# A change to a kernel

A Trainium2 kernel in raw Bass. Each change is traced through the code before it is run; then its result is given, and at the end why.

## The inputs

From the reference program:

~~~python
kernel_name = 'mk_adaln_ffn_d1_seqx_r8_f92179'
_drawn_inputs = setup_inputs
def setup_inputs(seed: int=0):
    np.random.seed(seed)
    _w = jnp.asarray
    def _rec_inputs():
        import jax
        import jax.numpy as jnp
        _rk = jax.random.key(seed)
        x = 7.22e-05 + 1 * jax.random.normal(jax.random.fold_in(_rk, 1), (16, 128, 256), jnp.float32)
        _lenS = 128 - jax.random.randint(jax.random.fold_in(_rk, 7), (16,), 0, max(1, 128 // 4) + 1, jnp.int32)
        _lenS2 = 128 - jax.random.randint(jax.random.fold_in(_rk, 8), (16,), 0, max(1, 128 // 4) + 1, jnp.int32)
        cond_2048 = jax.random.bernoulli(jax.random.fold_in(_rk, 11), 0.5063, (16, 256)).astype(jnp.float32)
        return (x, cond_2048)
    x, cond_2048 = _rec_inputs()
    def _L0_cond_setup():
        import jax, jax.numpy as jnp
        import numpy as np
        NH = 8
        NEG = -1e+30
        key = jax.random.key(seed)
        k1, k2, k3, k4 = jax.random.split(key, 4)
        B, D, T = (4, 128, 256)
        x = jax.random.normal(k1, (B, D, T), dtype=jnp.float32)
        mask = jax.random.randint(k2, (B, T), 0, 2).astype(jnp.float32)
        lim = float(np.sqrt(6.0 / (D + D)))
        Wq = jax.random.uniform(k3, (D, D), dtype=jnp.float32, minval=-lim, maxval=lim)
        Wo = jax.random.uniform(k4, (D, D), dtype=jnp.float32, minval=-lim, maxval=lim)
        return {'x': x, 'mask': mask, 'Wq': Wq, 'Wo': Wo}
    _L0_cond_all = _L0_cond_setup()
    _L0_cond_in = {k: v for k, v in _L0_cond_all.items() if k in ('Wq', 'Wo')}
    del _L0_cond_all
    def _L0_ffn_setup():
        import jax, jax.numpy as jnp
        import numpy as np
        B, S, H, I, E = (2, 256, 256, 176, 8)
        TOP_K = 2
        key = jax.random.key(seed)
        k0, k1, k2, k3, k4 = jax.random.split(key, 5)
        scale = float(np.sqrt(2.0 / (H + I)))
        return {'hidden_states': jax.random.normal(k0, (B, S, H), dtype=jnp.float32), 'router_w': jax.random.normal(k1, (E, H), dtype=jnp.float32) * H ** (-0.5), 'gate_w': jax.random.normal(k2, (E, I, H), dtype=jnp.float32) * scale, 'up_w': jax.random.normal(k3, (E, I, H), dtype=jnp.float32) * scale, 'down_w': jax.random.normal(k4, (E, H, I), dtype=jnp.float32) * scale}
    _L0_ffn_all = _L0_ffn_setup()
    _L0_ffn_in = {k: v for k, v in _L0_ffn_all.items() if k in ('router_w', 'gate_w', 'up_w', 'down_w')}
    del _L0_ffn_all
    return {'x': x, 'cond_2048': cond_2048, 'L0_cond_Wq': _L0_cond_in['Wq'], 'L0_cond_Wo': _L0_cond_in['Wo'], 'L0_ffn_router_w': _L0_ffn_in['router_w'], 'L0_ffn_gate_w': _L0_ffn_in['gate_w'], 'L0_ffn_up_w': _L0_ffn_in['up_w'], 'L0_ffn_down_w': _L0_ffn_in['down_w']}
def setup_inputs(seed=0):
    import zlib
    import numpy as np
    out = dict(_drawn_inputs(seed))
    spreads = {}
    factors = {}
    for name, (base, spread) in spreads.items():
        noise = np.random.default_rng([zlib.crc32(name.encode()), seed]).standard_normal(out[name].shape)
        drawn = base * np.exp(spread * noise) if base else spread * noise
        out[name] = jnp.asarray(drawn.astype(out[name].dtype))
    for name, factor in factors.items():
        out[name] = (out[name] * factor).astype(out[name].dtype)
    return out
~~~

## The kernel

This version passes the check below. Parts that the changes do not touch are left out, as marked.

~~~python
from contextlib import ExitStack
import numpy as np
import concourse.bass as bass
from concourse import mybir
F32 = mybir.dt.float32
BF16 = mybir.dt.bfloat16
I32 = mybir.dt.int32
U32 = mybir.dt.uint32
ALU = mybir.AluOpType
ACT = mybir.ActivationFunctionType
AX = mybir.AxisListType
P = 128
NEG = -1e30
NH = 8
DK = P // NH
RING = 3
SRING = 6
LEFT = [0, 1, 2, 0, 1, 0]
RIGHT = [0, 0, 0, 1, 1, 2]
LEFT_RUNS = [(0, 0, 3), (3, 0, 2), (5, 0, 1)]
RIGHT_RUNS = [(0, 0, -3), (3, 1, -2), (5, 2, 1)]
ROW_MASK = len(LEFT) * DK
ROW_MAX = ROW_MASK + 1
ROWS1 = ROW_MASK + 1
ROWS2 = ROW_MAX + 2
STACK_DMAS = len(LEFT_RUNS) + len(RIGHT_RUNS) + 1
def adaln_ffn(nc, x, cond, wqT, woT, routerT, guT, dnT, out):
    B, D, T = x.shape
    E = routerT.shape[1]
    I2 = guT.shape[2]
    I = I2 // 2
    IR = I - P
    NT = T // P
    VC = 2 * DK
    HG = P // VC
    TOK = B * D
    SLOT_TILES = TOK // P + E - 1
    NS = SLOT_TILES
    assert D == P and NT == 2 and B == 16
    ctx = ExitStack()
    with ctx:
        def sb(name, shape, dt=F32):
            return ctx.enter_context(nc.sbuf_tensor(name, shape, dt))
        def sem(name):
            return ctx.enter_context(nc.semaphore(name))
        def sems(name, n):
            return [sem(f"{name}{i}") for i in range(n)]
        bank = [ctx.enter_context(nc.psum_tensor(f"bank{i}", [P, 512], F32)) for i in range(8)]
        parts_dram = [nc.dram_tensor(f"parts_dram{r}", [2, 3, P, T], BF16, kind="Internal").ap() for r in range(RING)]
        mask_dram = nc.dram_tensor("mask_dram", [B, 2, NH, T], BF16, kind="Internal").ap()
        rows_dram = nc.dram_tensor("rows_dram", [TOK, 2 * T], F32, kind="Internal").ap()
        ident = sb("ident", [P, P])
        ident_b = sb("ident_b", [P, P], BF16)
        before = sb("before", [P, P], BF16)
        ones_b = sb("ones_b", [P, P], BF16)
        iota_p = sb("iota_p", [P, 1])
        iota_col = sb("iota_col", [P, P])
        iota_col_b = sb("iota_col_b", [P, P], BF16)
        iota_e = sb("iota_e", [P, B, E])
        iota_b = sb("iota_b", [P, B, NS], BF16)
        iota_s = sb("iota_s", [P, B, NS])
        fill = sb("fill", [P, E, B])
        tile_e = sb("tile_e", [1, NS, E])
        wq_sb = sb("wq_sb", [P, P])
        wo_sb = sb("wo_sb", [P, P])
        rt_sb = sb("rt_sb", [P, NT, E])
        gu_sb = sb("gu_sb", [P, NT, E, I2])
        dn_sb = sb("dn_sb", [P, E, T])
        dn2_sb = sb("dn2_sb", [IR, E, T])
        cond_sb = sb("cond_sb", [B, T])
        mask2 = sb("mask2", [B, 2, T], BF16)
        cond_all = sb("cond_all", [P, B, T])
        x_sb = sb("x_sb", [P, B, T])
        q_sb = sb("q_sb", [P, RING, T])
        rest = sb("rest", [P, T])
# ... lines 76 to 93 left out
        first = sb("first", [P, B])
# ... lines 95 to 124 left out
        gotT = sb("gotT", [P, 2, NT, P])
        silu = sb("silu", [P, 2, I])
        act_sb = sb("act_sb", [P, 2, I])
        actT = sb("actT", [P, 2, NT, P])
        y_sb = [sb(f"y_sb{r}", [P, T]) for r in range(SRING)]
        consts_made = sem("consts_made")
        iotas_made = sem("iotas_made")
        rows_made = sem("rows_made")
        cond_in = sem("cond_in")
        cond_all_in = sem("cond_all_in")
        weights_in = sem("weights_in")
        router_in = sem("router_in")
        experts_in = sem("experts_in")
        x_first_in = sem("x_first_in")
        x_rest_in = sem("x_rest_in")
        bias_made = sem("bias_made")
        mask_out = sem("mask_out")
        x_out = sem("x_out")
        q_done = sem("q_done")
        q_copied = sem("q_copied")
        parts_step = sem("parts_step")
        parts_made = sem("parts_made")
        parts_out = sems("parts_out", RING)
        stack_in = sems("stack_in", RING)
        vt_done = sem("vt_done")
        vt_copied = sem("vt_copied")
# ... lines 151 to 155 left out
        neg_copied = sem("neg_copied")
        max_in = sems("max_in", 2)
        s2_done = sem("s2_done")
        exp_done = sem("exp_done")
# ... lines 160 to 167 left out
        h_copied = sem("h_copied")
        h_out = sems("h_out", RING)
        hT_done = sem("hT_done")
        hT_copied = sem("hT_copied")
# ... lines 172 to 181 left out
        routed = sem("routed")
        got_in = sems("got_in", SRING)
        g_turned = sem("g_turned")
        g_copied = sem("g_copied")
# ... lines 186 to 191 left out
        y_done = sem("y_done")
        y_out = sems("y_out", SRING)
        class Step:
            def __init__(self, c, j, n, items, peeled):
                self.c, self.j, self.n, self.items, self.peeled = c, j, n, items, peeled
            def has(self, d):
                return not self.peeled or 0 <= self.c + d < self.items
            def first(self, d, k):
                return self.peeled and self.c + d < k
            def at(self, d, times=1, plus=0):
                if self.peeled:
                    return times * (self.c + d) + plus
                return self.j * (self.n * times) + (times * (self.c + d) + plus)
            def slot(self, d):
                return (self.c + d) % self.n
            def use(self, d, times=1, plus=0):
                k = times * ((self.c + d) // self.n) + plus
                return k if self.peeled else self.j * times + k
        def run_steps(eng, step, n, items, first, loops, last):
            for c in range(first):
                step(Step(c, 0, n, items, True))
            with eng.Fori(0, loops) as j:
                for u in range(n):
                    step(Step(first + u, j, n, items, False))
            for c in range(first + n * loops, last):
                step(Step(c, 0, n, items, True))
        def attention_steps(eng, step):
            run_steps(eng, step, RING, B, 2, 4, B + 2)
        def expert_steps(eng, step):
            run_steps(eng, step, SRING, NS, 4, 3, NS + 3)
        block = ctx.enter_context(nc.Block())
        @block.gpsimd
        def _(pool):
            g = nc.gpsimd
            n_waits = [0]
            def wait_step(semaphore, value):
                pool.wait_ge(semaphore, value)
                if not isinstance(value, int):
                    n_waits[0] += 1
                    g.tensor_tensor(idle[:, n_waits[0]:n_waits[0] + 1], one_e[0:1, 0:1], one_e[0:1, 0:1], ALU.add)
            g.memset(ident[:, :], 0.0).then_inc(consts_made, 1)
            g.memset(before[:, :], 1.0).then_inc(consts_made, 1)
            g.memset(ones_b[:, :], 1.0).then_inc(consts_made, 1)
            pool.wait_ge(consts_made, 3)
            g.affine_select(out=ident[:, :], in_=ident[:, :], compare_op=ALU.not_equal, fill=1.0, base=0,
                            pattern=[[-1, P]], channel_multiplier=1).then_inc(consts_made, 1)
            g.affine_select(out=before[:, :], in_=before[:, :], compare_op=ALU.is_gt, fill=0.0, base=0,
                            pattern=[[1, P]], channel_multiplier=-1).then_inc(consts_made, 1)
            pool.wait_ge(consts_made, 5)
            g.tensor_copy(ident_b[:, :], ident[:, :]).then_inc(consts_made, 1)
            g.memset(one_e[:, :], 1.0).then_inc(consts_made, 1)
            pool.wait_ge(consts_made, 7)
            pool.wait_ge(cond_all_in, 32)
            def make_parts(st, d):
                k, pt = st.slot(d), parts[:, st.slot(d)]
                wait_step(q_copied, st.at(d, 1, 1))
                if not st.first(d, RING):
                    wait_step(parts_out[k], st.use(d, 16))
                g.tensor_copy(pt[:, 0, 0, :], q_sb[:, k, :]).then_inc(parts_step, 1)
                wait_step(parts_step, st.at(d, 3, 1))
                g.tensor_tensor(rest[:, :], q_sb[:, k, :], pt[:, 0, 0, :], ALU.subtract).then_inc(parts_step, 1)
                wait_step(parts_step, st.at(d, 3, 2))
                g.tensor_copy(pt[:, 0, 1, :], rest[:, :]).then_inc(parts_step, 1)
                wait_step(parts_step, st.at(d, 3, 3))
                g.tensor_tensor(pt[:, 0, 2, :], rest[:, :], pt[:, 0, 1, :], ALU.subtract).then_inc(parts_made, 1)
                wait_step(parts_made, st.at(d, 4, 1))
                b = st.at(d)
                mask = cond_all[:, bass.ds(b, 1), :].rearrange("p o t -> p (o t)")
                for p in range(3):
                    g.tensor_tensor(pt[:, 1, p, :], pt[:, 0, p, :], mask, ALU.mult).then_inc(parts_made, 1)
            make_parts(Step(0, 0, RING, B, True), 0)
            make_parts(Step(1, 0, RING, B, True), 0)
            def step(st):
                if st.has(2):
                    make_parts(st, 2)
            attention_steps(pool, step)
            def iota(ap, pattern, base=0, per_partition=0):
                g.iota(ap, pattern, base=base, channel_multiplier=per_partition,
                       allow_small_or_imprecise_dtypes=True).then_inc(iotas_made, 1)
            iota(iota_p[:, :], [[0, 1]], 0, 1)
            iota(iota_col_b[:, :], [[1, P]])
            iota(iota_e[:, :, :], [[0, B], [1, E]], -E)
            iota(iota_b[:, :, :], [[1, B], [0, NS]])
            iota(iota_s[:, :, :], [[0, B], [1, NS]])
            iota(fill[:, :, :], [[0, E], [P, B]])
            iota(tile_e[:, :, :], [[1, NS], [0, E]])
            for k in range(RING):
                pool.wait_ge(h_out[k], 16 * len(range(k, B, RING)))
            pool.wait_ge(x_out, 16)
            pool.wait_ge(take_made, 1)
            out_rows = out.rearrange("b d t -> (b d) t")
            for n in range(NS + SRING):
                c, m = n % SRING, n - SRING
                if m >= 0:
                    pool.wait_ge(y_done, m + 1)
                    if m == 0:
                        pool.wait_ge(routed, 1)
                    g.indirect_dma_start(out_rows, bass.IndirectOffsetOnAxis(ap=put_i[:, m:m + 1], axis=0),
                                         y_sb[c][:, :], None, bounds_check=TOK - 1,
                                         oob_is_err=False).then_inc(y_out[c], 16)
                if n < NS:
                    g.indirect_dma_start(got[c][:, :], None, rows_dram[:, :],
                                         bass.IndirectOffsetOnAxis(ap=take_i[:, n:n + 1], axis=0)).then_inc(got_in[c], 16)
            for c in range(SRING):
                pool.wait_ge(y_out[c], 16 * len(range(c, NS, SRING)))
        @block.sync
        def _(sp):
            sp.dma_start(wq_sb[:, :], wqT).then_inc(weights_in, 16)
            sp.dma_start(x_sb[:, 0:2, :], x[0:2].rearrange("b d t -> d b t")).then_inc(x_first_in, 16)
            sp.dma_start(cond_sb[:, :], cond).then_inc(cond_in, 16)
            def load_cond(a, b):
                sp.dma_start(cond_all[:, a:b, :].rearrange("p b t -> p (b t)"),
                             cond[a:b, :].rearrange("(o b) t -> o (b t)", o=1).to_broadcast([P, (b - a) * T])).then_inc(cond_all_in, 16)
            load_cond(0, 2)
            sp.wait_ge(bias_made, 2)
            for side in range(2):
                sp.dma_start(mask_dram[:, side, :, :],
                             mask2[:, side:side + 1, :].to_broadcast([B, NH, T])).then_inc(mask_out, 16)
            load_cond(2, B)
            sp.dma_start(x_sb[:, 2:4, :], x[2:4].rearrange("b d t -> d b t")).then_inc(x_rest_in, 16)
            sp.dma_start(x_sb[:, 4:B, :], x[4:B].rearrange("b d t -> d b t")).then_inc(x_rest_in, 16)
            sp.dma_start(wo_sb[:, :], woT).then_inc(weights_in, 16)
            sp.dma_start(rt_sb[:, :, :], routerT.rearrange("(k p) e -> p k e", p=P)).then_inc(router_in, 16)
            def ready(st, *values):
                return values if st.peeled else [sp.snap(a) for a in values]
            def write_parts(st, d):
                k = st.slot(d)
                sp.wait_ge(parts_made, st.at(d, 4, 4))
                sp.dma_start(parts_dram[k].rearrange("s p r t -> r (s p) t"),
                             parts[:, k, :, :, :].rearrange("r s p t -> r (s p) t")).then_inc(parts_out[k], 16)
            def read_stack(st, d):
                k = st.slot(d)
                b, = ready(st, st.at(d))
                if not st.first(d, RING):
                    sp.wait_ge(s2_done, st.at(d - RING, NH, NH))
                sp.dma_start(stack[k][ROW_MASK:ROW_MASK + 1, :, :, :],
                             mask_dram[bass.ds(b, 1), :, :, :]).then_inc(stack_in[k], 16)
                sp.wait_ge(parts_out[k], st.use(d, 16, 16))
                for side, runs in enumerate((LEFT_RUNS, RIGHT_RUNS)):
                    for row, p, n in runs:
                        src = parts_dram[k][side, p:p + max(n, 1)].rearrange("p (k h) t -> p k (h t)", h=NH)
                        if n > 0:
                            src = src.rearrange("p k w -> (p k) w")
                        else:
                            src = src.to_broadcast([-n, DK, NH * T])
                        sp.dma_start(stack[k][row * DK:(row + abs(n)) * DK, side, :, :].rearrange("r h t -> r (h t)"),
                                     src).then_inc(stack_in[k], 16)
            def write_max(st, d, half):
                sp.wait_ge(neg_copied, st.at(d, 2, half + 1))
                n = NH // 2
                sp.dma_start(stack[st.slot(d)][ROW_MAX:ROW_MAX + 2, 1, half * n:half * n + n, :],
                             neg_rows[:, half, :]).then_inc(max_in[half], 16)
            write_parts(Step(0, 0, RING, B, True), 0)
            sp.wait_ge(mask_out, 32)
            sp.wait_ge(rows_made, RING)
            read_stack(Step(0, 0, RING, B, True), 0)
            write_parts(Step(1, 0, RING, B, True), 0)
            for k in range(NT):
                sp.dma_start(gu_sb[:, k, :, :], guT[:, k * P:(k + 1) * P, :].rearrange("e p i -> p e i")).then_inc(experts_in, 16)
            sp.dma_start(dn_sb[:, :, :], dnT[:, 0:P, :].rearrange("e i t -> i e t")).then_inc(experts_in, 16)
            sp.dma_start(dn2_sb[:, :, :], dnT[:, P:I, :].rearrange("e i t -> i e t")).then_inc(experts_in, 16)
            sp.dma_start(rows_dram[:, T:2 * T], x.rearrange("b d t -> (b d) t")).then_inc(x_out, 16)
            def step(st):
                if st.has(1):
                    read_stack(st, 1)
                if st.has(-1):
                    write_max(st, -1, 1)
                if st.has(2):
                    write_parts(st, 2)
                if st.has(-2):
                    t, copied = ready(st, st.at(-2, P), st.at(-2, 1, 1))
                    sp.wait_ge(h_copied, copied)
                    sp.dma_start(rows_dram[bass.ds(t, P), 0:T], h_sb[:, st.slot(-2), :]).then_inc(h_out[st.slot(-2)], 16)
                if st.has(0):
                    write_max(st, 0, 0)
            attention_steps(sp, step)
        @block.tensor
        def _(pe):
            t_ = nc.tensor
            def project_q(st, d):
                if st.first(d, 3):
                    pe.wait_ge(*((x_first_in, 16) if st.first(d, 2) else (x_rest_in, 32)))
                b = st.at(d)
                if not st.first(d, 1):
                    pe.wait_ge(q_copied, st.at(d))
                t_.matmul(bank[5][:, 0:T], wq_sb[:, :], x_sb[:, bass.ds(b, 1), :].rearrange("p o t -> p (o t)"), start=True, stop=True).then_inc(q_done, 1)
            def turn_values(st, d):
                pe.wait_ge(q_copied, st.at(d, 1, 1))
                if not st.first(d, 2):
                    pe.wait_ge(neg_copied, st.at(d - 2, 2, 2))
                elif not st.first(d, 1):
                    pe.wait_ge(vt_copied, 1)
                for k in range(NT):
                    mm = t_.transpose(bank[6][:, k * P:(k + 1) * P], q_sb[:, st.slot(d), k * P:(k + 1) * P], ident[:, :])
                mm.then_inc(vt_done, 1)
            def turn_max(st, d, half):
                pe.wait_ge(neg_made, st.at(d, 2, half + 1))
                last = d + (2 if half == 1 else 1)
                last = min(st.c + last, B) if st.peeled else st.at(last)
                pe.wait_ge(vt_copied, last if half == 1 else (min(st.c + d + 2, B) if st.peeled else st.at(d, 1, 2)))
                if half == 0 and not st.first(d, 1):
                    pe.wait_ge(neg_copied, st.at(d, 2))
                to = bank[6][:, :].bitcast(BF16)
                for q in range(NT):
                    mm = t_.transpose(to[0:NH, q * P:(q + 1) * P],
                                      neg_max[:, half, q, :, :].rearrange("p a h -> p (a h)"), ident_b[:, :])
                mm.then_inc(neg_turned, 1)
            def scores_for_max(st, h):
                k = st.slot(0)
                if h == 0:
                    pe.wait_ge(stack_in[k], st.use(0, 16 * STACK_DMAS, 16 * STACK_DMAS))
                if h >= 2 or not st.first(0, 1):
                    pe.wait_ge(max_done, st.at(0, NH, h - 1))
                for q in range(NT):
                    mm = t_.matmul(bank[h % 2][:, q * T:(q + 1) * T], stack[k][0:ROWS1, 1, h, q * P:(q + 1) * P],
                                   stack[k][0:ROWS1, 0, h, :], start=True, stop=True)
                mm.then_inc(s1_done, 1)
            def scores_for_exp(st, h):
                k = st.slot(-1)
                if h % 4 == 0:
                    pe.wait_ge(max_in[h // 4], st.at(-1, 16, 16))
                if h >= 2 or not st.first(-1, 1):
                    pe.wait_ge(exp_done, st.at(-1, NH, h - 1))
                for q in range(NT):
                    mm = t_.matmul(bank[2 + h % 2][:, q * T:(q + 1) * T], stack[k][0:ROWS2, 0, h, q * P:(q + 1) * P],
                                   stack[k][0:ROWS2, 1, h, :], start=True, stop=True)
                mm.then_inc(s2_done, 1)
            def apply_probs(st, d, g):
                pe.wait_ge(exp_done, st.at(d, NH, HG * (g + 1)))
                if g == 0:
                    if not st.first(d, 1):
                        pe.wait_ge(pv_copied, st.at(d))
                    pe.wait_ge(vt_copied, st.at(d, 1, 1))
                for k in range(NT):
                    for c in range(HG):
                        mm = t_.matmul(bank[4][c * VC:(c + 1) * VC, g * T:(g + 1) * T], v_sb[:, st.slot(d), k, HG * g + c, :],
                                       probs[:, HG * g + c, k, :], start=(k == 0), stop=(k == NT - 1))
                mm.then_inc(pv_done, 1)
            def turn_products(st):
                pe.wait_ge(pv_copied, st.at(-2, 1, 1))
                if not st.first(-2, 1):
                    pe.wait_ge(lg_copied, st.at(-2))
                for q in range(NT):
                    for g in range(NH // HG):
                        mm = t_.transpose(bank[7][:, (q * NT + g) * P:(q * NT + g + 1) * P],
                                          pv_sb[:, g, q * P:(q + 1) * P], ident[:, :])
                mm.then_inc(pvT_done, 1)
            def turn_context(st):
                pe.wait_ge(norm_done, st.at(-2, 1, 1))
                for k in range(NT):
                    mm = t_.transpose(bank[7][:, k * P:(k + 1) * P], ctx_sb[:, k, :], ident[:, :])
                mm.then_inc(ctxT_done, 1)
            def project_out(st):
                pe.wait_ge(ctxT_copied, st.at(-2, 1, 1))
                t_.matmul(bank[7][:, 0:T], wo_sb[:, :], ctxT[:, :], start=True, stop=True).then_inc(h_done, 1)
            def turn_hidden(st):
                pe.wait_ge(h_copied, st.at(-2, 1, 1))
                for k in range(NT):
                    mm = t_.transpose(bank[7][:, k * P:(k + 1) * P], h_sb[:, st.slot(-2), k * P:(k + 1) * P], ident[:, :])
                mm.then_inc(hT_done, 1)
            def router(st):
                pe.wait_ge(hT_copied, st.at(-2, 1, 1))
                for k in range(NT):
                    mm = t_.matmul(bank[7][:, 0:E], hT[:, k, :], rt_sb[:, k, :], start=(k == 0), stop=(k == NT - 1))
                mm.then_inc(lg_done, 1)
            pe.wait_ge(weights_in, 32)
            pe.wait_ge(router_in, 16)
            pe.wait_ge(consts_made, 7)
            s0 = Step(0, 0, RING, B, True)
            project_q(s0, 0)
            project_q(s0, 1)
            turn_values(s0, 0)
            def step(st):
                for h in range(NH):
                    if st.has(0):
                        scores_for_max(st, h)
                    if st.has(-1):
                        scores_for_exp(st, h)
                    if h == 0 and st.has(-1):
                        turn_max(st, -1, 1)
                    if h == 0 and st.has(-2):
                        apply_probs(st, -2, 1)
                    if h == 1 and st.has(2):
                        project_q(st, 2)
                    if h == 2 and st.has(-2):
                        turn_products(st)
                    if h == 3 and st.has(1):
                        turn_values(st, 1)
                    if h == 4 and st.has(-2):
                        turn_context(st)
                    if h == 5 and st.has(-2):
                        project_out(st)
                    if h == 5 and st.has(-1):
                        apply_probs(st, -1, 0)
                    if h == 6 and st.has(-2):
                        turn_hidden(st)
                    if h == 6 and st.has(0):
                        turn_max(st, 0, 0)
                    if h == 7 and st.has(-2):
                        router(st)
            attention_steps(pe, step)
            pe.wait_ge(onehot_made, 1)
            hot = onehot_b[:, :, :].rearrange("p b e -> p (b e)")
            t_.matmul(bank[0][:, 0:B * E], before[:, :], hot, start=True, stop=False)
            for d in range(1, B):
                mm = t_.matmul(bank[0][:, d * E:B * E], ones_b[:, :], hot[:, 0:(B - d) * E], start=False, stop=(d == B - 1))
            for b in range(B):
                mm = t_.matmul(bank[1][:, 0:E], ones_b[:, :], onehot_b[:, b, :], start=(b == 0), stop=(b == B - 1))
            mm.then_inc(ranks_done, 1)
            pe.wait_ge(cols_made, 1)
# ... lines 502 to 505 left out
            pe.wait_ge(routed, 1)
            pe.wait_ge(experts_in, 64)
            def expert_of(st, d):
                m = st.at(d)
                return pe.value_load(expert_i[0:1, bass.ds(m, 1)], min_val=0, max_val=E - 1)
            def slot_step(st):
                if st.has(0):
                    c = st.slot(0)
                    pe.wait_ge(got_in[c], st.use(0, 16, 16))
                    if not st.first(0, 1):
                        pe.wait_ge(g_copied, st.at(0))
                    for k in range(NT):
                        mm = t_.transpose(bank[0][:, k * P:(k + 1) * P], got[c][:, k * P:(k + 1) * P], ident[:, :])
                    mm.then_inc(g_turned, 1)
                if st.has(-1):
                    m2 = (st.c - 1) % 2
                    e = expert_of(st, -1)
                    pe.wait_ge(g_copied, st.at(-1, 1, 1))
                    if not st.first(-1, 2):
                        pe.wait_ge(act_done, st.at(-1, 1, -1))
                    for k in range(NT):
                        mm = t_.matmul(bank[1 + m2][:, 0:I2], gotT[:, m2, k, :],
                                       gu_sb[:, k, bass.ds(e, 1), :].rearrange("p a i -> p (a i)"),
                                       start=(k == 0), stop=(k == NT - 1))
                    mm.then_inc(gu_done, 1)
                if st.has(-2):
                    m2 = (st.c - 2) % 2
                    pe.wait_ge(act_done, st.at(-2, 1, 1))
                    if not st.first(-2, 1):
                        pe.wait_ge(a_copied, st.at(-2))
                    t_.transpose(bank[3][:, 0:P], act_sb[:, m2, 0:P], ident[:, :])
                    t_.transpose(bank[3][0:IR, P:2 * P], act_sb[:, m2, P:I], ident[:, :]).then_inc(a_turned, 1)
                if st.has(-3):
                    m2 = (st.c - 3) % 2
                    e = expert_of(st, -3)
                    pe.wait_ge(a_copied, st.at(-3, 1, 1))
                    if not st.first(-3, 2):
                        pe.wait_ge(y_done, st.at(-3, 1, -1))
                    t_.matmul(bank[4 + m2][:, 0:T], actT[:, m2, 0, :],
# ... lines 545 to 550 left out
        def _(act):
            a = nc.scalar
            def copy_q(st, d):
                pe_b = bank[5][:, 0:T]
                act.wait_ge(q_done, st.at(d, 1, 1))
                if not st.first(d, RING):
                    act.wait_ge(parts_made, st.at(d - RING, 4, 4))
                    act.wait_ge(vt_done, st.at(d - RING, 1, 1))
                a.copy(q_sb[:, st.slot(d), :], pe_b).then_inc(q_copied, 1)
            def exponential(st, h):
                act.wait_ge(s2_done, st.at(-1, NH, h + 1))
                if h % HG == 0 and not st.first(-1, 1):
                    act.wait_ge(pv_done, st.at(-1, 2, h // HG - 1))
                a.activation(probs[:, h, :, :].rearrange("p k t -> p (k t)"), bank[2 + h % 2][:, 0:NT * T], ACT.Exp,
                             scale=float(DK) ** -0.5).then_inc(exp_done, 1)
            s0 = Step(0, 0, RING, B, True)
            copy_q(s0, 0)
            copy_q(s0, 1)
            def step(st):
                for h in range(NH):
                    if st.has(-1):
                        exponential(st, h)
                    if h == 1 and st.has(-2):
                        act.wait_ge(pv_done, st.at(-2, 2, 2))
                        if not st.first(-2, 1):
                            act.wait_ge(pvT_done, st.at(-2))
                        a.copy(pv_sb[:, :, :].rearrange("p g t -> p (g t)"), bank[4][:, :]).then_inc(pv_copied, 1)
                    if h == 2 and st.has(2):
                        copy_q(st, 2)
                    if h == 4 and st.has(-2):
                        act.wait_ge(ctxT_done, st.at(-2, 1, 1))
                        a.copy(ctxT[:, :], bank[7][:, 0:T]).then_inc(ctxT_copied, 1)
                    if h == 5 and st.has(-2):
                        act.wait_ge(h_done, st.at(-2, 1, 1))
                        if not st.first(-2, RING):
                            act.wait_ge(h_out[st.slot(-2)], st.use(-2, 16))
                        a.copy(h_sb[:, st.slot(-2), :], bank[7][:, 0:T]).then_inc(h_copied, 1)
                    if h == 6 and st.has(-2):
                        act.wait_ge(hT_done, st.at(-2, 1, 1))
                        a.copy(hT[:, :, :].rearrange("p k d -> p (k d)"), bank[7][:, 0:T]).then_inc(hT_copied, 1)
                    if h == 7 and st.has(-2):
                        act.wait_ge(lg_done, st.at(-2, 1, 1))
                        b = st.at(-2)
                        a.copy(logits[:, bass.ds(b, 1), :].rearrange("p a e -> p (a e)"), bank[7][:, 0:E]).then_inc(lg_copied, 1)
            attention_steps(act, step)
            act.wait_ge(gap_made, 1)
# ... lines 597 to 618 left out
        def _(dve):
# ... lines 620 to 630 left out
            def copy_values(st, d):
                dve.wait_ge(vt_done, st.at(d, 1, 1))
                v.tensor_copy(v_sb[:, st.slot(d), :, :, 0:DK],
                              bank[6][:, 0:T].rearrange("p (k c h) -> p k h c", k=NT, h=NH)).then_inc(vt_copied, 1)
            def copy_max(st, d, half):
                dve.wait_ge(neg_turned, st.at(d, 2, half + 1))
                if not st.first(d, 1):
                    dve.wait_ge(max_in[half], st.at(d, 16))
                v.tensor_copy(neg_rows[:, half, :], bank[6][:, :].bitcast(BF16)[0:NH, 0:T]).then_inc(neg_copied, 1)
            def negate_max(st, half):
                dve.wait_ge(max_done, st.at(0, NH, 4 * half + 4))
                v.tensor_scalar(neg_max[:, half, :, 0, :], row_max[:, half, :, :], -1.0, None, ALU.mult).then_inc(neg_hi_made, 1)
                dve.wait_ge(neg_hi_made, st.at(0, 2, half + 1))
                v.scalar_tensor_tensor(out=neg_max[:, half, :, 1, :], in0=row_max[:, half, :, :], scalar=-1.0,
                                       in1=neg_max[:, half, :, 0, :], op0=ALU.mult, op1=ALU.subtract).then_inc(neg_made, 1)
            copy_values(Step(0, 0, RING, B, True), 0)
            def normalize(st):
                dve.wait_ge(pvT_done, st.at(-2, 1, 1))
                pv = bank[7][:, :].rearrange("p (g c) -> p g c", c=VC)
                v.reciprocal(rsum[:, :], pv[:, :, DK]).then_inc(recip_done, 1)
                dve.wait_ge(recip_done, st.at(-2, 1, 1))
                v.tensor_tensor(ctx_sb[:, :, :].rearrange("p k (h c) -> p (k h) c", h=NH), pv[:, :, 0:DK],
                                rsum[:, :].rearrange("p (g o) -> p g o", o=1).to_broadcast([P, NT * NH, DK]),
                                ALU.mult).then_inc(norm_done, 1)
            def step(st):
                for h in range(NH):
                    if st.has(0):
                        dve.wait_ge(s1_done, st.at(0, NH, h + 1))
                        v.tensor_reduce(row_max[:, h // 4, :, h % 4:h % 4 + 1],
                                        bank[h % 2][:, 0:NT * T].rearrange("p (q k) -> p q k", q=NT), AX.X, ALU.max).then_inc(max_done, 1)
                    if h == 0 and st.has(-1):
                        copy_max(st, -1, 1)
                    if h == 3 and st.has(-2):
                        normalize(st)
                    if h == 4 and st.has(1):
                        copy_values(st, 1)
                    if h == 3 and st.has(0):
                        negate_max(st, 0)
                    if h == 6 and st.has(0):
                        copy_max(st, 0, 0)
                if st.has(0):
                    negate_max(st, 1)
            attention_steps(dve, step)
            steps = [0]
            def then(ins):
                steps[0] += 1
                ins.then_inc(route_step, 1)
                dve.wait_ge(route_step, steps[0])
            dve.wait_ge(lg_copied, B)
            dve.wait_ge(iotas_made, 7)
            for b in range(B):
                last = v.max(out=top[:, b, :], in_=logits[:, b, :])
            then(last)
            v.tensor_tensor(gap[:, :], top[:, :, 1], top[:, :, 0], ALU.subtract).then_inc(gap_made, 1)
            best = top[:, :, 0:1].to_broadcast([P, B, E])
            then(v.tensor_tensor(picked[:, :, :], logits[:, :, :], best, ALU.is_equal))
            then(v.tensor_tensor(picked[:, :, :], picked[:, :, :], iota_e[:, :, :], ALU.mult))
            then(v.tensor_reduce(first[:, :], picked[:, :, :], AX.X, ALU.min))
            first_b = first[:, :].rearrange("p (b o) -> p b o", o=1).to_broadcast([P, B, E])
            then(v.tensor_tensor(onehot[:, :, :], iota_e[:, :, :], first_b, ALU.is_equal))
            v.tensor_copy(onehot_b[:, :, :], onehot[:, :, :]).then_inc(onehot_made, 1)
            dve.wait_ge(gap_exp, 1)
            then(v.tensor_scalar(gate[:, :], gate[:, :], 1.0, None, ALU.add))
            then(v.reciprocal(gate[:, :], gate[:, :]))
            then(v.tensor_copy(w_part[:, 0, :], gate[:, :]))
# ... lines 696 to 699 left out
            then(v.tensor_copy(count[:, :], bank[1][:, 0:E]))
            then(v.tensor_tensor(filled[:, :, :], count[:, :].rearrange("p (e o) -> p e o", o=1).to_broadcast([P, E, B]),
                                 fill[:, :, :], ALU.is_gt))
            then(v.tensor_reduce(tiles[:, :], filled[:, :, :], AX.X, ALU.add))
            then(v.tensor_tensor_scan(tiles_to[:, :], one_e[:, :], tiles[:, :], 0.0, ALU.mult, ALU.add))
            then(v.tensor_tensor(start[:, :], tiles_to[:, :], tiles[:, :], ALU.subtract))
            start_b = start[:, :].rearrange("p (o e) -> p o e", o=1).to_broadcast([P, B, E])
            then(v.scalar_tensor_tensor(out=place[:, :, :], in0=start_b, scalar=float(P),
                                        in1=bank[0][:, 0:B * E].rearrange("p (b e) -> p b e", b=B), op0=ALU.mult, op1=ALU.add))
            then(v.tensor_tensor(place[:, :, :], place[:, :, :], onehot[:, :, :], ALU.mult))
            then(v.tensor_reduce(pos[:, :], place[:, :, :], AX.X, ALU.add))
            then(v.tensor_copy(pos_i[:, :], pos[:, :]))
            then(v.tensor_scalar(hi_i[:, :], pos_i[:, :], 7, None, ALU.logical_shift_right))
            then(v.tensor_scalar(lo_i[:, :], pos_i[:, :], P - 1, None, ALU.bitwise_and))
            then(v.tensor_copy(hi[:, :], hi_i[:, :]))
            then(v.tensor_copy(lo[:, :], lo_i[:, :]))
            for b in range(B):
                v.tensor_scalar(lo_hot[:, b, :], iota_col_b[:, :], lo[:, b:b + 1], None, ALU.is_equal)
            def per_token(ap):
                return ap.rearrange("p (b o) -> p b o", o=1).to_broadcast([P, B, NS])
            then(v.tensor_tensor(cols[:, :, 0, :], iota_s[:, :, :], per_token(hi[:, :]), ALU.is_equal))
            v.tensor_tensor(cols[:, :, 1, :], cols[:, :, 0, :], iota_b[:, :, :], ALU.mult)
            v.tensor_scalar(cols[:, :, 2, :], cols[:, :, 0, :], iota_p[:, 0:1], None, ALU.mult)
            for p in range(3):
                last = v.tensor_tensor(cols[:, :, 3 + p, :], cols[:, :, 0, :], per_token(w_part[:, p, :]), ALU.mult)
            last.then_inc(cols_made, 1)
            to_b = tiles_to[0:1, :].rearrange("p (o e) -> p o e", o=1).to_broadcast([1, NS, E])
            then(v.tensor_tensor(expert_cmp[:, :, :], tile_e[:, :, :], to_b, ALU.is_ge))
# ... lines 728 to 755 left out
def kernel(x, cond_2048, L0_cond_Wq, L0_cond_Wo, L0_ffn_router_w, L0_ffn_gate_w, L0_ffn_up_w, L0_ffn_down_w):
# ... lines 757 to 761 left out
    wqT = np.asarray(L0_cond_Wq).reshape(NH, dk, -1).transpose(2, 1, 0).reshape(-1, NH * dk)
# ... lines 763 to 769 left out
    for name, a in data.items():
        a = np.ascontiguousarray(a)
        arrays[f"in_{name}"] = a
        args.append(nc.dram_tensor(f"in_{name}", a.shape, mb.dt.from_np(a.dtype), kind="ExternalInput").ap())
    args.append(nc.dram_tensor("out_0", x.shape, mb.dt.from_np(x.dtype), kind="ExternalOutput").ap())
# ... lines 775 to 778 left out
~~~

## The check

Each version is built for the chip and then run in the instruction-level simulator with its race detector on. The run must end, and the outputs must be finite and agree with the reference within bounds. A version can fail by a data race, a semaphore race, a deadlock, NaN or inf, wrong values, a read of memory that it has not written, or a refusal by the build. The simulator fills memory that was never written with NaN and refuses most reads of bytes that still belong to an earlier tile.

## Change 1, to the kernel above

~~~diff
--- before.py
+++ after.py
@@ -54,7 +54,6 @@
         before = sb("before", [P, P], BF16)
         ones_b = sb("ones_b", [P, P], BF16)
         iota_p = sb("iota_p", [P, 1])
-        iota_col = sb("iota_col", [P, P])
         iota_col_b = sb("iota_col_b", [P, P], BF16)
         iota_e = sb("iota_e", [P, B, E])
         iota_b = sb("iota_b", [P, B, NS], BF16)
@@ -131,12 +130,12 @@
         iotas_made = sem("iotas_made")
         rows_made = sem("rows_made")
         cond_in = sem("cond_in")
-        cond_all_in = sem("cond_all_in")
-        weights_in = sem("weights_in")
+        cond_all_in = sems("cond_all_in", 3)
+        wq_in = sem("wq_in")
+        wo_in = sem("wo_in")
         router_in = sem("router_in")
         experts_in = sem("experts_in")
-        x_first_in = sem("x_first_in")
-        x_rest_in = sem("x_rest_in")
+        x_in = sems("x_in", 3)
         bias_made = sem("bias_made")
         mask_out = sem("mask_out")
         x_out = sem("x_out")
@@ -207,16 +206,18 @@
             def use(self, d, times=1, plus=0):
                 k = times * ((self.c + d) // self.n) + plus
                 return k if self.peeled else self.j * times + k
-        def run_steps(eng, step, n, items, first, loops, last):
+        def run_steps(eng, step, n, items, first, loops, last, before_loop=None):
             for c in range(first):
                 step(Step(c, 0, n, items, True))
+            if before_loop is not None:
+                before_loop()
             with eng.Fori(0, loops) as j:
                 for u in range(n):
                     step(Step(first + u, j, n, items, False))
             for c in range(first + n * loops, last):
                 step(Step(c, 0, n, items, True))
-        def attention_steps(eng, step):
-            run_steps(eng, step, RING, B, 2, 4, B + 2)
+        def attention_steps(eng, step, before_loop=None):
+            run_steps(eng, step, RING, B, 2, 4, B + 2, before_loop)
         def expert_steps(eng, step):
             run_steps(eng, step, SRING, NS, 4, 3, NS + 3)
         block = ctx.enter_context(nc.Block())
@@ -241,9 +242,10 @@
             g.tensor_copy(ident_b[:, :], ident[:, :]).then_inc(consts_made, 1)
             g.memset(one_e[:, :], 1.0).then_inc(consts_made, 1)
             pool.wait_ge(consts_made, 7)
-            pool.wait_ge(cond_all_in, 32)
             def make_parts(st, d):
                 k, pt = st.slot(d), parts[:, st.slot(d)]
+                if st.first(d, 4):
+                    pool.wait_ge(cond_all_in[0 if st.first(d, 2) else 1], 16)
                 wait_step(q_copied, st.at(d, 1, 1))
                 if not st.first(d, RING):
                     wait_step(parts_out[k], st.use(d, 16))
@@ -264,7 +266,7 @@
             def step(st):
                 if st.has(2):
                     make_parts(st, 2)
-            attention_steps(pool, step)
+            attention_steps(pool, step, lambda: pool.wait_ge(cond_all_in[2], 16))
             def iota(ap, pattern, base=0, per_partition=0):
                 g.iota(ap, pattern, base=base, channel_multiplier=per_partition,
                        allow_small_or_imprecise_dtypes=True).then_inc(iotas_made, 1)
@@ -277,7 +279,7 @@
             iota(tile_e[:, :, :], [[1, NS], [0, E]])
             for k in range(RING):
                 pool.wait_ge(h_out[k], 16 * len(range(k, B, RING)))
-            pool.wait_ge(x_out, 16)
+            pool.wait_ge(x_out, 16 * B)
             pool.wait_ge(take_made, 1)
             out_rows = out.rearrange("b d t -> (b d) t")
             for n in range(NS + SRING):
@@ -296,22 +298,19 @@
                 pool.wait_ge(y_out[c], 16 * len(range(c, NS, SRING)))
         @block.sync
         def _(sp):
-            sp.dma_start(wq_sb[:, :], wqT).then_inc(weights_in, 16)
-            sp.dma_start(x_sb[:, 0:2, :], x[0:2].rearrange("b d t -> d b t")).then_inc(x_first_in, 16)
+            sp.dma_start(wq_sb[:, :], wqT).then_inc(wq_in, 16)
+            sp.dma_start(x_sb[:, 0:2, :], x[0:2].rearrange("b d t -> d b t")).then_inc(x_in[0], 16)
             sp.dma_start(cond_sb[:, :], cond).then_inc(cond_in, 16)
-            def load_cond(a, b):
+            def load_cond(i, a, b):
                 sp.dma_start(cond_all[:, a:b, :].rearrange("p b t -> p (b t)"),
-                             cond[a:b, :].rearrange("(o b) t -> o (b t)", o=1).to_broadcast([P, (b - a) * T])).then_inc(cond_all_in, 16)
-            load_cond(0, 2)
+                             cond[a:b, :].rearrange("(o b) t -> o (b t)", o=1).to_broadcast([P, (b - a) * T])).then_inc(cond_all_in[i], 16)
+            load_cond(0, 0, 2)
             sp.wait_ge(bias_made, 2)
             for side in range(2):
                 sp.dma_start(mask_dram[:, side, :, :],
                              mask2[:, side:side + 1, :].to_broadcast([B, NH, T])).then_inc(mask_out, 16)
-            load_cond(2, B)
-            sp.dma_start(x_sb[:, 2:4, :], x[2:4].rearrange("b d t -> d b t")).then_inc(x_rest_in, 16)
-            sp.dma_start(x_sb[:, 4:B, :], x[4:B].rearrange("b d t -> d b t")).then_inc(x_rest_in, 16)
-            sp.dma_start(wo_sb[:, :], woT).then_inc(weights_in, 16)
-            sp.dma_start(rt_sb[:, :, :], routerT.rearrange("(k p) e -> p k e", p=P)).then_inc(router_in, 16)
+            load_cond(1, 2, 4)
+            sp.dma_start(x_sb[:, 2:4, :], x[2:4].rearrange("b d t -> d b t")).then_inc(x_in[1], 16)
             def ready(st, *values):
                 return values if st.peeled else [sp.snap(a) for a in values]
             def write_parts(st, d):
@@ -346,31 +345,39 @@
             sp.wait_ge(rows_made, RING)
             read_stack(Step(0, 0, RING, B, True), 0)
             write_parts(Step(1, 0, RING, B, True), 0)
-            for k in range(NT):
-                sp.dma_start(gu_sb[:, k, :, :], guT[:, k * P:(k + 1) * P, :].rearrange("e p i -> p e i")).then_inc(experts_in, 16)
-            sp.dma_start(dn_sb[:, :, :], dnT[:, 0:P, :].rearrange("e i t -> i e t")).then_inc(experts_in, 16)
-            sp.dma_start(dn2_sb[:, :, :], dnT[:, P:I, :].rearrange("e i t -> i e t")).then_inc(experts_in, 16)
-            sp.dma_start(rows_dram[:, T:2 * T], x.rearrange("b d t -> (b d) t")).then_inc(x_out, 16)
+            sp.dma_start(wo_sb[:, :], woT).then_inc(wo_in, 16)
+            sp.dma_start(rt_sb[:, :, :], routerT.rearrange("(k p) e -> p k e", p=P)).then_inc(router_in, 16)
             def step(st):
+                if st.has(1) and not st.first(1, 2):
+                    write_parts(st, 1)
+                if st.has(-1):
+                    write_max(st, -1, 1)
                 if st.has(1):
                     read_stack(st, 1)
-                if st.has(-1):
-                    write_max(st, -1, 1)
-                if st.has(2):
-                    write_parts(st, 2)
+                if st.has(0):
+                    write_max(st, 0, 0)
                 if st.has(-2):
-                    t, copied = ready(st, st.at(-2, P), st.at(-2, 1, 1))
+                    t, b, copied = ready(st, st.at(-2, P), st.at(-2), st.at(-2, 1, 1))
                     sp.wait_ge(h_copied, copied)
                     sp.dma_start(rows_dram[bass.ds(t, P), 0:T], h_sb[:, st.slot(-2), :]).then_inc(h_out[st.slot(-2)], 16)
-                if st.has(0):
-                    write_max(st, 0, 0)
+                    sp.dma_start(rows_dram[bass.ds(t, P), T:2 * T],
+                                 x_sb[:, bass.ds(b, 1), :].rearrange("p a t -> p (a t)")).then_inc(x_out, 16)
+                if st.peeled and st.c == 0:
+                    load_cond(2, 4, B)
+                    sp.dma_start(x_sb[:, 4:B, :], x[4:B].rearrange("b d t -> d b t")).then_inc(x_in[2], 16)
+                if st.peeled and st.c in (14, 15):
+                    k = st.c - 14
+                    sp.dma_start(gu_sb[:, k, :, :], guT[:, k * P:(k + 1) * P, :].rearrange("e p i -> p e i")).then_inc(experts_in, 16)
+                if st.peeled and st.c == 16:
+                    sp.dma_start(dn_sb[:, :, :], dnT[:, 0:P, :].rearrange("e i t -> i e t")).then_inc(experts_in, 16)
+                    sp.dma_start(dn2_sb[:, :, :], dnT[:, P:I, :].rearrange("e i t -> i e t")).then_inc(experts_in, 16)
             attention_steps(sp, step)
         @block.tensor
         def _(pe):
             t_ = nc.tensor
             def project_q(st, d):
-                if st.first(d, 3):
-                    pe.wait_ge(*((x_first_in, 16) if st.first(d, 2) else (x_rest_in, 32)))
+                if st.first(d, 4):
+                    pe.wait_ge(x_in[0 if st.first(d, 2) else 1], 16)
                 b = st.at(d)
                 if not st.first(d, 1):
                     pe.wait_ge(q_copied, st.at(d))
@@ -443,6 +450,8 @@
                 mm.then_inc(ctxT_done, 1)
             def project_out(st):
                 pe.wait_ge(ctxT_copied, st.at(-2, 1, 1))
+                if st.first(-2, 1):
+                    pe.wait_ge(wo_in, 16)
                 t_.matmul(bank[7][:, 0:T], wo_sb[:, :], ctxT[:, :], start=True, stop=True).then_inc(h_done, 1)
             def turn_hidden(st):
                 pe.wait_ge(h_copied, st.at(-2, 1, 1))
@@ -451,11 +460,12 @@
                 mm.then_inc(hT_done, 1)
             def router(st):
                 pe.wait_ge(hT_copied, st.at(-2, 1, 1))
+                if st.first(-2, 1):
+                    pe.wait_ge(router_in, 16)
                 for k in range(NT):
                     mm = t_.matmul(bank[7][:, 0:E], hT[:, k, :], rt_sb[:, k, :], start=(k == 0), stop=(k == NT - 1))
                 mm.then_inc(lg_done, 1)
-            pe.wait_ge(weights_in, 32)
-            pe.wait_ge(router_in, 16)
+            pe.wait_ge(wq_in, 16)
             pe.wait_ge(consts_made, 7)
             s0 = Step(0, 0, RING, B, True)
             project_q(s0, 0)
@@ -479,17 +489,17 @@
                         turn_values(st, 1)
                     if h == 4 and st.has(-2):
                         turn_context(st)
+                    if h == 5 and st.has(0):
+                        turn_max(st, 0, 0)
                     if h == 5 and st.has(-2):
                         project_out(st)
                     if h == 5 and st.has(-1):
                         apply_probs(st, -1, 0)
                     if h == 6 and st.has(-2):
                         turn_hidden(st)
-                    if h == 6 and st.has(0):
-                        turn_max(st, 0, 0)
                     if h == 7 and st.has(-2):
                         router(st)
-            attention_steps(pe, step)
+            attention_steps(pe, step, lambda: pe.wait_ge(x_in[2], 16))
             pe.wait_ge(onehot_made, 1)
             hot = onehot_b[:, :, :].rearrange("p b e -> p (b e)")
             t_.matmul(bank[0][:, 0:B * E], before[:, :], hot, start=True, stop=False)
@@ -666,7 +676,7 @@
                         copy_values(st, 1)
                     if h == 3 and st.has(0):
                         negate_max(st, 0)
-                    if h == 6 and st.has(0):
+                    if h == 5 and st.has(0):
                         copy_max(st, 0, 0)
                 if st.has(0):
                     negate_max(st, 1)
~~~

### Trace

1. The diff, hunk by hunk.
 - `iota_col` is dropped.
 - `cond_all_in` becomes three semaphores. `weights_in` becomes `wq_in` and `wo_in`. `x_first_in` and `x_rest_in` become `x_in[0..2]`.
 - `run_steps` and `attention_steps` gain `before_loop`, called after the peeled steps and before `Fori`.
 - Pool: `make_parts` waits on `cond_all_in[0/1]`, and `before_loop` waits on `cond_all_in[2]`. The `x_out` wait becomes `16 * B`.
 - SP preamble: the `cond_all` load 2:B is split, the `x_sb` load 4:B, `wo_sb` and `rt_sb` move later, and the expert and x-row DMAs leave.
 - SP step: reordered. `write_parts` is now for item c+1. x rows go from `x_sb` to `rows_dram`. The late loads sit at c = 0, 14, 15, 16.
 - PE: `project_q` waits on `x_in`. `project_out` gains a `wo_in` wait and `router` gains a `router_in` wait, both under `st.first(-2, 1)`. Of the weight loads, the preamble waits only on `wq_in`. `turn_max(st, 0, 0)` moves to h == 5, bank 6.
 - DVE: `copy_max(st, 0, 0)` moves to h == 5.

2. `iota_col`: the printed iotas are `iota_p`, `iota_col_b`, `iota_e`, `iota_b`, `iota_s`, `fill`, `tile_e`. That is seven, matching `dve.wait_ge(iotas_made, 7)`, and no printed line names `iota_col`.

3. Step ranges. `run_steps(eng, step, RING, B, 2, 4, B + 2)` gives peeled c = 0, 1, then loop c = 2..13 (n = 3, four trips), then peeled c = 14..17. `Step.first` is `self.peeled and self.c + d < k`, so it is False in every loop step, the first trip included.

4. `x_in` in `project_q`. Items 0 and 1 (s0, d = 0, 1) wait on `x_in[0]`. Item 2 (c = 0, d = 2) and item 3 (c = 1) have 2 < 4 and 3 < 4 and wait on `x_in[1]`. Item 4 is projected at c = 2 inside the loop, after `lambda: pe.wait_ge(x_in[2], 16)`. SP issues that load at the end of its step 0, after `write_max(st, 0, 0)`, which needs only step 0 of PE and DVE. So every projected slice of `x_sb` is covered, and no cycle arises.

5. `cond_all_in` in `make_parts`. Items 0 and 1 use index 0, items 2 and 3 (c = 0, 1 with d = 2) use index 1, and item 4 onward comes after the `before_loop` wait on index 2. One DMA increments each semaphore, so 16 means that DMA alone.

6. SP step order: can `write_parts` for c+1 overwrite DRAM still being read?
 - Coverage: c = 0 is skipped by `not st.first(1, 2)` (1 < 2). c = 1 writes item 2, the loop writes items 3..14, and c = 14 writes item 15. Items 0 and 1 are in the preamble.
 - Item c+1 reuses the `parts_dram` slot of item c-2. In step c-1 SP ran `write_max` for item c-2, half 1, waiting for `neg_copied` 2(c-2)+2. That follows the maxima of item c-2, whose scores waited for all seven `stack_in` DMAs. The earlier reads have therefore ended.
 - The pool's make_parts(c+1) ran in its step c-1, so `parts_made` 4(c+1)+4 does not depend on SP's step c.
 - `read_stack(c+1)` waits for `s2_done` 8(c-2)+8, which PE reaches in step c-1. `write_max` for (c-1, 1) needs PE only up to h == 0 of step c. No cycle here.

7. `turn_max` at h == 5. It waits for `neg_made` 2c+1 (DVE h == 3), `vt_copied` c+2 (DVE h == 4) and `neg_copied` 2c (an earlier copy). DVE at h == 5 first reduces head 5, whose scores PE issues before `turn_max`, and then waits for `neg_turned` 2c+1. PE's later waits at h == 5 (`ctxT_copied`, `exp_done`, `pv_copied`) come from ACT, which does not wait for `neg_copied` in this stretch; the `vt_copied` wait there is already covered by `turn_max`'s own. Bank 6 is next written by `turn_max(-1, 1)` at h == 0 of step c+1; its `neg_made` 2c+2 follows the copy in DVE order. This move closes.

8. x rows. SP reads `x_sb` item c-2 after `h_copied` for that item, which descends from the PE matmul that followed the `x_in` wait. Row b·128+d of `rows_dram` receives x[b, d, :], as before. There are 16 DMAs over c = 2..17, so `x_out` ends at 256 = `16 * B`, the pool's full total. Shared in-flight increments do no harm when the wait is for all of them.

9. Experts: two gu loads (c = 14, 15 with k = 0, 1) and two dn loads (c = 16) give 64, matching `pe.wait_ge(experts_in, 64)`. That wait sits before `slot_step`'s use of `gu_sb` (that section is partly left out).

10. Moved waits on PE. The removed lines are `pe.wait_ge(weights_in, 32)` and `pe.wait_ge(router_in, 16)`, which ran before anything else. The replacements are `if st.first(-2, 1): pe.wait_ge(wo_in, 16)` and `if st.first(-2, 1): pe.wait_ge(router_in, 16)`. In which step are these emitted?
 - c = 0, 1: `st.has(-2)` is `0 <= c - 2`, False, so `project_out` and `router` are not called.
 - c = 2 (item 0): called, but this is a loop step with `peeled` False, so `first` is False.
 - c = 3..13: likewise False.
 - c = 14..17: peeled, but c - 2 = 12..15, not below 1.
 So neither wait is emitted in any step.

11. Does something else order `wo_sb`? SP writes it with `sp.dma_start(wo_sb[:, :], woT).then_inc(wo_in, 16)`, after write_parts(1). The name `wo_in` is new, and the diff adds it only at its declaration, that increment and the dead wait. PE reads it in `t_.matmul(bank[7][:, 0:T], wo_sb[:, :], ctxT[:, :], ...)` from c = 2. The waits reaching PE by then (`stack_in`, `max_in`, `x_in`) count other DMAs. Some of those were issued later on the same SP queue, but the Trainium skill's DMA page says completion is not FIFO per issuing engine and that only the full completion increment tells that a DMA's data has landed. Even `x_in[2]`, issued after `wo_sb`, does not show that `wo_sb` landed. The DMA write and the matmul read are unordered.

12. `rt_sb` has the same shape: the printed lines contain no `router_in` wait that executes, and `router` reads `rt_sb` at c = 2, h == 7. `project_out` at h == 5 comes first.

13. Weighing. Reordered SP, bank 6, `x_out` and the split loads all close. The fault is the guard that can never be true, leaving `wo_sb` (and by the printed lines `rt_sb`) read with no wait on the load. In time the load has probably landed long before step 2, so the values would likely be right and no NaN read, but the race detector judges ordering, and the missing edge exists on every schedule. The forecast is a data race on `wo_sb` between the SP load and the `project_out` matmul.

Verdict before the run: it fails with a data race (chance of passing: 4 in 100).

### Result

The version passed the check.

## Why change 1 passed

A near version failed with a semaphore race:

~~~text
SemaphoreRace: SP (I-431) increments semaphore 104:cond_all_in from 16 to 32 and is not ordered after Pool (I-65)'s wait for it >= 16, which can be met by SP (I-427) (incremented it to 16) and also by this update: on hardware the wait may pass after either.
~~~

From that version to this one (the hunks that bear on the fault; 2 others are left out):

~~~diff
--- before.py
+++ after.py
@@ -131,11 +131,10 @@
         rows_made = sem("rows_made")
         cond_in = sem("cond_in")
-        cond_all_in = sem("cond_all_in")
+        cond_all_in = sems("cond_all_in", 3)
         wq_in = sem("wq_in")
         wo_in = sem("wo_in")
         router_in = sem("router_in")
         experts_in = sem("experts_in")
-        x_first_in = sem("x_first_in")
-        x_rest_in = sem("x_rest_in")
+        x_in = sems("x_in", 3)
         bias_made = sem("bias_made")
         mask_out = sem("mask_out")
@@ -208,7 +207,9 @@
                 k = times * ((self.c + d) // self.n) + plus
                 return k if self.peeled else self.j * times + k
-        def run_steps(eng, step, n, items, first, loops, last):
+        def run_steps(eng, step, n, items, first, loops, last, before_loop=None):
             for c in range(first):
                 step(Step(c, 0, n, items, True))
+            if before_loop is not None:
+                before_loop()
             with eng.Fori(0, loops) as j:
                 for u in range(n):
@@ -216,6 +217,6 @@
             for c in range(first + n * loops, last):
                 step(Step(c, 0, n, items, True))
-        def attention_steps(eng, step):
-            run_steps(eng, step, RING, B, 2, 4, B + 2)
+        def attention_steps(eng, step, before_loop=None):
+            run_steps(eng, step, RING, B, 2, 4, B + 2, before_loop)
         def expert_steps(eng, step):
             run_steps(eng, step, SRING, NS, 4, 3, NS + 3)
@@ -242,9 +243,8 @@
             g.memset(one_e[:, :], 1.0).then_inc(consts_made, 1)
             pool.wait_ge(consts_made, 7)
-            pool.wait_ge(cond_all_in, 16)
             def make_parts(st, d):
                 k, pt = st.slot(d), parts[:, st.slot(d)]
-                if st.first(d, 5) and not st.first(d, 2):
-                    pool.wait_ge(cond_all_in, 48 if not st.first(d, 4) else 32)
+                if st.first(d, 4):
+                    pool.wait_ge(cond_all_in[0 if st.first(d, 2) else 1], 16)
                 wait_step(q_copied, st.at(d, 1, 1))
                 if not st.first(d, RING):
@@ -267,5 +267,5 @@
                 if st.has(2):
                     make_parts(st, 2)
-            attention_steps(pool, step)
+            attention_steps(pool, step, lambda: pool.wait_ge(cond_all_in[2], 16))
             def iota(ap, pattern, base=0, per_partition=0):
                 g.iota(ap, pattern, base=base, channel_multiplier=per_partition,
@@ -300,16 +300,16 @@
         def _(sp):
             sp.dma_start(wq_sb[:, :], wqT).then_inc(wq_in, 16)
-            sp.dma_start(x_sb[:, 0:2, :], x[0:2].rearrange("b d t -> d b t")).then_inc(x_first_in, 16)
+            sp.dma_start(x_sb[:, 0:2, :], x[0:2].rearrange("b d t -> d b t")).then_inc(x_in[0], 16)
             sp.dma_start(cond_sb[:, :], cond).then_inc(cond_in, 16)
-            def load_cond(a, b):
+            def load_cond(i, a, b):
                 sp.dma_start(cond_all[:, a:b, :].rearrange("p b t -> p (b t)"),
-                             cond[a:b, :].rearrange("(o b) t -> o (b t)", o=1).to_broadcast([P, (b - a) * T])).then_inc(cond_all_in, 16)
-            load_cond(0, 2)
+                             cond[a:b, :].rearrange("(o b) t -> o (b t)", o=1).to_broadcast([P, (b - a) * T])).then_inc(cond_all_in[i], 16)
+            load_cond(0, 0, 2)
             sp.wait_ge(bias_made, 2)
             for side in range(2):
                 sp.dma_start(mask_dram[:, side, :, :],
                              mask2[:, side:side + 1, :].to_broadcast([B, NH, T])).then_inc(mask_out, 16)
-            load_cond(2, 4)
-            sp.dma_start(x_sb[:, 2:4, :], x[2:4].rearrange("b d t -> d b t")).then_inc(x_rest_in, 16)
+            load_cond(1, 2, 4)
+            sp.dma_start(x_sb[:, 2:4, :], x[2:4].rearrange("b d t -> d b t")).then_inc(x_in[1], 16)
             def ready(st, *values):
                 return values if st.peeled else [sp.snap(a) for a in values]
@@ -364,6 +364,6 @@
                                  x_sb[:, bass.ds(b, 1), :].rearrange("p a t -> p (a t)")).then_inc(x_out, 16)
                 if st.peeled and st.c == 0:
-                    load_cond(4, B)
-                    sp.dma_start(x_sb[:, 4:B, :], x[4:B].rearrange("b d t -> d b t")).then_inc(x_rest_in, 16)
+                    load_cond(2, 4, B)
+                    sp.dma_start(x_sb[:, 4:B, :], x[4:B].rearrange("b d t -> d b t")).then_inc(x_in[2], 16)
                 if st.peeled and st.c in (14, 15):
                     k = st.c - 14
~~~

Two places could have broken.

The near version counted three `load_cond` DMAs on one `cond_all_in`, and Pool waited for 16 and 32; its wait for 48 was written but never emitted. Its message names the pair: SP I-431 raises the count from 16 to 32 without being ordered after Pool's wait for 16, which either update can meet. The DMA page gives the reason: engines finish independently, so a second DMA's increments can fill the first one's count. This version gives each load its own semaphore. `lambda: pool.wait_ge(cond_all_in[2], 16)` replaces a wait for item 4 that `first` could never emit in the loop. `x_rest_in` likewise counted two loads; the message does not name it.

The other place is `wo_sb` and `rt_sb`, whose guarded waits are never emitted. PE still runs `pe.wait_ge(x_in[2], 16)` before the loop. SP issues that load after both weight loads. All three have 128 as their slowest dimension, so by the page's rule k is 16. The page says a semaphore increment lands only after every earlier write from its SDMA engine, so 16 there implies both weights landed. That the detector uses this edge is likely; no message shows it.

On a chip. No chip run of this version is shown, and a pass in the simulator leaves that open.

The trace in hindsight. Step 11 went wrong: "Even `x_in[2]`, issued after `wo_sb`, does not show that `wo_sb` landed." It took "completion is not FIFO per issuing engine" as covering every pair of DMAs. The same passage makes the increment a strongly ordered write behind all earlier writes of its engine, and its counterexample is a later DMA with k = 1 after one with k = 16. The engine counts were never worked out. The 128-partition shapes of `wo_sb`, `rt_sb` and `x_sb[:, 4:B, :]` give 16 each, and `attention_steps(pe, step, lambda: pe.wait_ge(x_in[2], 16))` stands before the loop.

Step 10 is right that neither guarded wait is emitted. Step 12's reading of `rt_sb` falls with step 11, and so does step 13's "the missing edge exists on every schedule". The passing version keeps the dead guards, but not the race. Step 5 rightly closed the semaphore split that the near version lacked.

To carry over. When a DMA's own wait is removed or never emitted, check whether a later DMA from the same issuing engine, using all 16 SDMA engines, is awaited in full before the read. When loads are split, give each separately awaited load its own semaphore, unless each later load's increment is ordered after the earlier wait or after the increments that wait counted.
